# A change to a kernel

A Trainium2 kernel in raw Bass. Each change is traced through the code before it is run; then its result is given, and at the end why.

## The inputs

The reference program's inputs, by name, type and shape:

~~~text
L0_attn_query: float32 [16, 1024, 512]
L0_attn_key_param: float32 [1, 32, 512]
L0_attn_Wq: float32 [512, 512]
L0_attn_bq: float32 [512]
L0_attn_Wk: float32 [512, 512]
L0_attn_bk: float32 [512]
L0_attn_Wv: float32 [512, 512]
L0_attn_bv: float32 [512]
L0_attn_Wo: float32 [512, 512]
L0_attn_bo: float32 [512]
L0_ffn_Win: float32 [512, 64]
L0_ffn_bin_: float32 [64]
L0_ffn_W1: float32 [64, 16]
L0_ffn_b1: float32 [64, 16]
L0_ffn_W2: float32 [64, 16]
L0_ffn_b2: float32 [64]
L0_ffn_Wout: float32 [64, 512]
L0_ffn_bout: float32 [512]
~~~

## The kernel

This version passes the check below. Parts that the changes do not touch are left out, as marked.

~~~python
from contextlib import ExitStack
import concourse.bass as bass
from concourse import mybir
F32 = mybir.dt.float32
F32R = mybir.dt.float32r
BF16 = mybir.dt.bfloat16
I32 = mybir.dt.int32
ALU = mybir.AluOpType
ACT = mybir.ActivationFunctionType
AX = mybir.AxisListType
P = 128
GROUP = 4
UNROLL = 16
LOWEST = -3.0e38
EPS = 1e-5
LAG_X = 0
LAG_SCORE = 1
LAG_SIDE = 2
LAG_STEP = 3
LAG_COUNT = 4
LAG_CHECK = 8
LAG_PROB = 9
LAG_G = 21
LAG_PART = 22
LAG_XB = 22
LAG_WO = 23
LAG_NORM1 = 24
LAG_Y = 25
LAG_YT = 26
LAG_S = 27
LAG_HINGE = 30
LAG_SPLIT = 34
LAG_OUT = 34
LAG_NORM2 = 35
LAG_FINAL = 36
FILL = 3
def build_kernel(nc, query, key_param, Wq, bq, Wk, bk, Wv, bv, Wo, bo,
                 Win, bin_, W1, b1, W2, b2, Wout, bout, out):
    B, L, D = query.shape
    S = key_param.shape[1]
    M, INNER = W1.shape
    HD = Wq.shape[1]
    E = 32
    H = HD // E
    C = D // P
    TILES = B * L // P
    KH = M * INNER // P
    HPC = P // S
    SCALE = 1.0 / float(E) ** 0.5
    TOP = 8
    assert D == HD == H * S == 512 and E == S == 32 and M * 2 == P and TILES % UNROLL == 0
    HALF = L // H
# ... lines 53 to 56 left out
    with ExitStack() as ctx:
        def sb(name, shape, dt=F32):
            return ctx.enter_context(nc.sbuf_tensor(name, shape, dt))
        def sem(name):
            return ctx.enter_context(nc.semaphore(name))
        XR, YR, OR, UR, HR = 4, 16, 4, 8, 2
        GR, STAGES, SETS = 3, 2, 5
# ... lines 64 to 101 left out
        both = sb("both", [P, GROUP * P])
        split = sb("split", [P, GROUP * P], F32R)
        sum2 = sb("sum2", [P, 2])
        minus_mean2 = sb("minus_mean2", [P, 2])
        var2 = sb("var2", [P, 2])
        ve2 = sb("ve2", [P, 1])
        rstd2 = sb("rstd2", [P, 2])
        shift2 = sb("shift2", [P, 2])
        o_sb = sb("o_sb", [P, OR, D])
        A_hi = sb("A_hi", [P, C, D], F32R)
        A_lo = sb("A_lo", [P, C, D], F32R)
        G_sb = sb("G_sb", [P, GR, 6, D], F32R)
        G_parts = sb("G_parts", [P, 2, D], F32R)
        V_rep, VT_rep = pT[:, 0:H * P], pT[:, C * C * HPC * P:C * C * HPC * P + D]
        G_COLS = ((1, "raw"), (3, "raw"), (0, "raw"), (2, "raw"), (1, "hi"), (1, "lo"), (3, "hi"), (3, "lo"))
        G_dram = nc.dram_tensor("G_of_heads", [H, P, len(G_COLS) * D], F32, kind="Internal").ap()
        bias_rows = sb("bias_rows", [P, D], F32R)
        pick_c = sb("pick_c", [P, P], F32R)
        bo_row = both[0:1, :]
        Win_sb = sb("Win_sb", [P, C, P])
        Wout_hi = sb("Wout_hi", [P, D], F32R)
        Wout_lo = sb("Wout_lo", [P, D], F32R)
        second = sb("second", [P, GROUP * P], F32R)
        ones_row = second[0:1, 0:P].bitcast(F32)
        bin_sb = sb("bin_sb", [P, 1])
# ... lines 127 to 137 left out
        END = 12
# ... lines 139 to 154 left out
        banks = [ctx.enter_context(nc.psum_tensor(f"bank{i}", [P, 512], F32)) for i in range(8)]
# ... lines 156 to 159 left out
        s_store = [sem(f"s_store{i}") for i in range(OR)]
        s_xT, s_xhi, s_xlo = sem("s_xT"), sem("s_xhi"), sem("s_xlo")
        s_score, s_top, s_cum, s_cand, s_tau = sem("s_score"), sem("s_top"), sem("s_cum"), sem("s_cand"), sem("s_tau")
        s_u1, s_above, s_side, s_sums, s_sumc, s_twice, s_inv, s_step = (
            sem("s_u1"), sem("s_above"), sem("s_side"), sem("s_sums"), sem("s_sumc"), sem("s_twice"),
            sem("s_inv"), sem("s_step"))
        s_count2 = sem("s_count2")
        s_differs, s_opens, s_any, s_checked = (
            sem("s_differs"), sem("s_opens"), sem("s_any"), sem("s_checked"))
        s_u, s_uT, s_p, s_o = sem("s_u"), sem("s_uT"), sem("s_p"), sem("s_o")
        s_V, s_Vc = sem("s_V"), sem("s_Vc")
        s_vT, s_vTc, s_Gmm, s_Gev = sem("s_vT"), sem("s_vTc"), sem("s_Gmm"), sem("s_Gev")
        s_made_hi, s_made, s_made_st = sem("s_made_hi"), sem("s_made"), sem("s_made_st")
        s_phi, s_plo = sem("s_phi"), sem("s_plo")
        s_Gst = [sem(f"s_Gst{r}") for r in range(STAGES)]
        s_G = [sem(f"s_G{r}") for r in range(GR)]
        s_xr = [sem(f"s_xr{i}") for i in range(YR)]
        s_r1, s_mean1, s_var1, s_ve1, s_rstd1, s_shift1 = (
            sem("s_r1"), sem("s_mean1"), sem("s_var1"), sem("s_ve1"), sem("s_rstd1"), sem("s_shift1"))
        s_y, s_yT, s_yTc, s_s = sem("s_y"), sem("s_yT"), sem("s_yTc"), sem("s_s")
        s_sc = sem("s_sc")
        s_hinge, s_acc = sem("s_hinge"), sem("s_acc")
        s_high, s_ones = sem("s_high"), sem("s_ones")
        s_upper, s_both, s_hi, s_lo = sem("s_upper"), sem("s_both"), sem("s_hi"), sem("s_lo")
        s_f, s_r2, s_mean2, s_var2 = sem("s_f"), sem("s_r2"), sem("s_mean2"), sem("s_var2")
# ... lines 185 to 199 left out
        SLOTS = TILES + LAG_WO
        def slots(eng, slot, count=SLOTS):
            for n in range(count):
                slot(n // UNROLL, n % UNROLL)
        def in_range(turn, j, lag):
            return not isinstance(turn, int) or 0 <= turn * UNROLL + j - lag < TILES
        def pool_steps(turn, j):
            return isinstance(turn, int) and turn * UNROLL + j < LAG_WO
        def vector_finishes(turn, j):
            return turn * UNROLL + j >= TILES + FILL
        LAST = TILES - GROUP
        ENDING = (LAST - GROUP, LAST)
        FIRST_END = SLOTS - LAG_NORM2
        ON_VECTOR = LAST - 6 * GROUP
        ALONE_S = TILES - LAG_YT
        ALONE_F = TILES + UNROLL - LAG_OUT
        def s_place(i):
            return xT_ps if i >= ALONE_S else ys_ps
        def f_place(i):
            if i >= LAST - 2 * GROUP:
                return (f_ps, uT_ps, o_ps[0], o_ps[1])[i % GROUP]
            return uT_ps if i >= ALONE_F and i % 2 else f_ps
        FINAL_P = list(range(FIRST_END - 1, FIRST_END + 4))
        FINAL_V = list(range(FIRST_END + 4, TILES, 2))
        FINAL_A = list(range(FIRST_END + 5, TILES, 2))
        SQUARE_V = [*range(FIRST_END, FIRST_END + 4), TILES - 3, TILES - 1]
        SQUARE_A = [i for i in range(FIRST_END, TILES) if i not in SQUARE_V]
        UNIT_SUMS = KH // 2 + 1
        def end_col(i):
            return slice(i - FIRST_END, i - FIRST_END + 1)
        def pair_cols(n):
            return slice(2 * n, 2 * n + 2)
        def final_end(eng, i, s_done):
            if i >= FIRST_END:
                eng.wait_ge(s_shift_end, (i - FIRST_END) // 2 + 1)
                scale, shift = rstd_end[:, end_col(i)], shift_end[:, end_col(i)]
            else:
                eng.wait_ge(s_shift2, i + 1)
                scale, shift = rstd2[:, i % 2:i % 2 + 1], shift2[:, i % 2:i % 2 + 1]
            row = y_sb[:, i % YR, :]
            if eng is nc.scalar:
                op = nc.scalar.activation(row, row, ACT.Identity, bias=shift, scale=scale)
            else:
                op = eng.tensor_scalar(row, row, scale, shift, ALU.mult, ALU.add)
            op.then_inc(s_done, 1)
        def finished(eng, i):
            for s_done, tiles in ((s_final_p, FINAL_P), (s_final_v, FINAL_V), (s_final_a, FINAL_A)):
                if i in tiles:
                    eng.wait_ge(s_done, tiles.index(i) + 1)
        def store_pair(eng, i, half):
            rows = out_rows[i // H, i % H:i % H + 2, half].rearrange("h r d -> r h d")
            eng.dma_start(rows, y_sb[half * HALF:(half + 1) * HALF, i % YR:i % YR + 2, :]).then_inc(s_store_end, 16)
        SUMS = ENDING[0] // GROUP * KH
        def end_sums(g):
            return z_ps[g][0:M, :]
        def hinges(turn, j, half):
            n = turn * UNROLL + j - LAG_HINGE
            lead, q = n - n % GROUP, n % GROUP
            return [(lead, 2 * q + half)] if 0 <= lead < ENDING[0] else []
        def split_lead(turn, j):
            n = turn * UNROLL + j - LAG_SPLIT
            return n if 0 <= n < ENDING[0] and n % GROUP == 0 else None
        def split_of(lead):
            return end_split[ENDING.index(lead)] if lead in ENDING else (split[:], second[:])
        def so_far(turn, j, lag):
            n = turn * UNROLL + j - lag + 1
            return min(max(n, 0), TILES) if isinstance(n, int) else n
        blocks, spare = [{(n, c): n * C + c for n in range(C) for c in range(C)}], list(range(C * C, C * C + C))
        for _ in range(1, TILES // UNROLL):
            old = blocks[-1]
            blocks.append({(n, c): old[c - 1, n] if c else spare[n] for n in range(C) for c in range(C)})
            spare = [old[C - 1, c] for c in range(C)]
        p_blocks = pT[:].rearrange("p (b a n) -> p b a n", a=HPC, n=P)
        def block_of(i, c):
            return blocks[i // UNROLL][i % H // HPC, c]
        PARTS_MADE = (1, 3)
        PLAIN_FROM = TILES - 22
        def parts_of(i):
            chunks = PARTS_MADE[:i // UNROLL] if i < PLAIN_FROM else ()
            return sorted(chunks, key=lambda c: block_of(i, c))
        def plain_of(i):
            return [c for c in range(C) if c not in parts_of(i)]
        def parts_before(i):
            return sum(bool(parts_of(n)) for n in range(i))
        def made_of(i):
            return PARTS_MADE[i // UNROLL] if i // UNROLL < len(PARTS_MADE) else None
        def G_cols(i):
            wanted = [G_COLS.index((c, "raw")) for c in plain_of(i)]
            wanted += [G_COLS.index((c, part)) for c in parts_of(i) for part in ("hi", "lo")]
            assert max(wanted) - min(wanted) + 1 == len(wanted)
            return min(wanted), max(wanted) + 1
        def G_of(i, c, kind):
            return G_sb[:, i % GR, G_COLS.index((c, kind)) - G_cols(i)[0], :]
        def parts_rows(i):
            places = [block_of(i, c) for c in parts_of(i)]
            if len(places) == 1:
                return slice(places[0], places[0] + 1)
            return slice(places[0], places[1] + 1, places[1] - places[0])
        def turns_of(turn, j, lag, ring):
            return turn * (UNROLL // ring) + (j - lag) // ring
        def batches(turn, j, half):
            lead = j - LAG_PROB
            if lead % GROUP < 2 and in_range(turn, j, LAG_PROB):
                yield lead - lead % GROUP, 2 * (lead % GROUP) + half
        def u_of(i):
            return u_sb[:, i // GROUP % 2, :, i % GROUP, :]
        def spread(row):
            return row.unsqueeze(2).broadcast_to([P, H, S])
        def by_head(row):
            return row.rearrange("p (h s) -> p h s", h=H)
        PIECES = H * C
        FIRST_UNIT = 5
        def pieces(turn, j):
            unit = turn * UNROLL + j - FIRST_UNIT
            return range(HPC * unit, HPC * unit + HPC) if 0 <= unit < PIECES // HPC else range(0)
        def piece(k):
            return k // (HPC * C), k // HPC % C, k % HPC
        def group_of(turn, i):
            return turn * (UNROLL // GROUP) + i // GROUP
        FIRST_LOADS, WLOADS = 5, 18
        IDLE_PASSES = (2, 3)
        FILLS = 10 + S
        CONSTS = FILLS + 4
        @block.sync
        def _(sp):
# ... lines 325 to 337 left out
            for j in range(2):
# ... lines 339 to 346 left out
                ]
            sp.wait_ge(s_zero, 1)
            for n, (dst, src) in enumerate(loads):
                if n == FIRST_LOADS:
                    for i in range(XR):
                        sp.dma_start(x_sb[:, i, :], x_tiles[0, i]).then_inc(s_x[i], 16)
                s_load = (s_kp, s_wk, s_wq, s_bias, s_bias)[n] if n < FIRST_LOADS else s_wload
                sp.dma_start(dst, src, allow_slow_non_contiguous=True).then_inc(s_load, 16)
            assert len(loads) == FIRST_LOADS + WLOADS
            LAG_STORE = LAG_FINAL + 2
            AHEAD = 2
            LAG_MADE = LAG_WO + 1
            def slot(turn, j):
                base = turn * UNROLL
                n = base + j + AHEAD
                if XR <= n < TILES:
                    sp.wait_ge(s_xT, n - XR + 1)
                    sp.dma_start(x_sb[:, n % XR, :], x_tiles[n // UNROLL, n % UNROLL]).then_inc(s_x[n % XR], 16)
                for k in pieces(turn, j - 2):
                    heads, c, a = piece(k)
                    if a < HPC - 1:
                        continue
                    r = k // HPC % STAGES
                    sp.wait_ge(s_Gev, k + 1)
                    for n in range(HPC):
                        places = G_dram[HPC * heads + n].rearrange("(a s) n -> s a n", s=S)
                        col = G_COLS.index((c, "raw"))
                        sp.dma_start(places[:, :, col * D:(col + 1) * D],
                                     y_sb[n * S:(n + 1) * S, r * HPC:(r + 1) * HPC, :]).then_inc(s_Gst[r], 16)
                if in_range(turn, j, LAG_G):
                    i = base + j - LAG_G
                    h = i % H
                    if i < H and h % HPC == 0:
                        for r in range(STAGES):
                            sp.wait_ge(s_Gst[r], 16 * HPC * (h // HPC + 1) * (C // STAGES))
                    if i >= H and made_of(i - H) is not None:
                        sp.wait_ge(s_made_st, 16 * (i - H + 1))
                    if i >= GR:
                        sp.wait_ge(s_o, i - GR + 1)
                        if made_of(i - GR) is not None:
                            sp.wait_ge(s_made, i - GR + 1)
                    first, last = G_cols(i)
                    sp.dma_start(G_sb[:, i % GR, 0:last - first].bitcast(F32).rearrange("p c n -> p (c n)"),
                                 G_dram[h, :, first * D:last * D]).then_inc(s_G[i % GR], 16)
                if in_range(turn, j, LAG_MADE) and made_of(base + j - LAG_MADE) is not None:
                    i = base + j - LAG_MADE
                    col = G_COLS.index((made_of(i), "hi"))
                    sp.wait_ge(s_made, i + 1)
                    sp.dma_start(G_dram[i % H, :, col * D:(col + 2) * D],
                                 G_parts[:].bitcast(F32).rearrange("p c n -> p (c n)")).then_inc(s_made_st, 16)
                if in_range(turn, j, LAG_XB):
                    i = j - LAG_XB
                    if base + i == 0:
                        for r in range(STAGES):
                            sp.wait_ge(s_Gst[r], 16 * (PIECES // STAGES))
                    halves = [x_rows[turn + i // H, i % H, half] for half in range(2)]
                    if not isinstance(turn, int) or base + i >= YR:
                        sp.wait_ge(s_final, base + i - YR + 1)
                    for half in range(2):
                        sp.dma_start(y_sb[half * HALF:(half + 1) * HALF, i % YR, :], halves[half]).then_inc(
                            s_xr[i % YR], 16)
                if in_range(turn, j, LAG_STORE):
# ... lines 409 to 411 left out
                    if base + i >= FIRST_END:
                        if i % 2:
                            finished(sp, base + i - 1)
                            finished(sp, base + i)
                            for half in (1, 0) if base + i < TILES - 1 else (1,):
                                store_pair(sp, base + i - 1, half)
                        return
                    if base + i == FIRST_END - 1:
                        place = y_sb[:, i % YR, :]
                        finished(sp, base + i)
                    else:
                        sp.wait_ge(s_final, base + i + 1)
                    for half in (1, 0):
                        sp.dma_start(halves[half], place[half * HALF:(half + 1) * HALF, :]).then_inc(
                                         s_store[i % OR], 16)
            slots(sp, slot, TILES + LAG_STORE)
            for r in range(OR):
                sp.wait_ge(s_store[r], 32 * (FIRST_END // OR))
            sp.wait_ge(s_store_end, 16 * END)
        @block.gpsimd
        def _(pool):
# ... lines 433 to 449 left out
            nc.gpsimd.memset(go_on[:, :, 0:1], 0.0).then_inc(s_const, 1)
            for n, row in enumerate((0, E)):
                pool.wait_ge(s_const, FILLS + 2 + n)
                nc.gpsimd.memset(pick_c[row:row + 1, :].bitcast(F32), 1.0).then_inc(s_const, 1)
            pool.wait_ge(s_wload, 16 * WLOADS)
            pool.wait_ge(s_const, CONSTS)
            def mean(t0, par, s_rows, total, s_mean, minus_mean, s_shift):
                if not isinstance(t0, int) or t0 >= 3:
                    pool.wait_ge(s_shift, t0 - 2)
                pool.wait_ge(s_rows, t0)
                nc.gpsimd.tensor_tensor(minus_mean[:, par:par + 1], total[:, par:par + 1], per_row[:],
                                        ALU.mult).then_inc(s_mean, 1)
            def norm(t0, par, s_var, var, s_ve, ve, s_mean, minus_mean, s_rstd, rstd, s_shift, shift, s_used):
                if not isinstance(t0, int) or t0 >= 2:
                    pool.wait_ge(s_rstd, t0 - 1)
                pool.wait_ge(s_var, t0)
                nc.gpsimd.tensor_scalar(ve[:], var[:, par:par + 1], 1.0 / D, EPS, ALU.mult, ALU.add).then_inc(s_ve, 1)
                if not isinstance(t0, int) or t0 >= 3:
                    pool.wait_ge(s_used, t0 - 2)
                    pool.wait_ge(s_shift, t0 - 2)
                pool.wait_ge(s_ve, t0)
                nc.gpsimd.tensor_tensor(rstd[:, par:par + 1], ve[:], minus_half[:], ALU.pow).then_inc(s_rstd, 1)
                pool.wait_ge(s_mean, t0)
                pool.wait_ge(s_rstd, t0)
                nc.gpsimd.tensor_tensor(shift[:, par:par + 1], minus_mean[:, par:par + 1], rstd[:, par:par + 1],
                                        ALU.mult).then_inc(s_shift, 1)
            def fold(s_in, t1, row, s_out):
                halves = by_head(row[:]).rearrange("p h (a s) -> p h a s", a=2)
                pool.wait_ge(s_in, t1)
                nc.gpsimd.tensor_tensor(halves[:, :, 0, :], halves[:, :, 0, :], halves[:, :, 1, :],
                                        ALU.add).then_inc(s_out, 1)
            def slot(turn, j):
# ... lines 482 to 500 left out
                lead = split_lead(turn, j)
                if lead is not None and lead < ON_VECTOR:
                    pool.wait_ge(s_upper, lead // GROUP + 1)
                    nc.gpsimd.tensor_tensor(both[0:M, :], acc[0:M, :], both[0:M, :], ALU.add).then_inc(s_both, 1)
                    pool.wait_ge(s_hi, lead // GROUP + 1)
                    nc.gpsimd.tensor_tensor(split[M:P, :], both[0:M, :], split[0:M, :].bitcast(F32),
                                            ALU.subtract).then_inc(s_lo, 1)
                    pool.wait_ge(s_lo, lead // GROUP + 1)
                if in_range(turn, j, LAG_PART) and parts_of(base + j - LAG_PART):
                    i = base + j - LAG_PART
                    rows = p_blocks[:, parts_rows(i), i % HPC, :]
                    hi, lo = (part[:, i % 2, 0:len(parts_of(i)) * P].rearrange("p (c n) -> p c n", n=P)
                              for part in (part_hi, part_lo))
                    pool.wait_ge(s_p, i // UNROLL * UNROLL + 3 * GROUP + i % H // HPC + 1)
                    pool.wait_ge(s_o, i - 1)
                    nc.gpsimd.tensor_copy(hi, rows).then_inc(s_phi, 1)
                    pool.wait_ge(s_phi, parts_before(i) + 1)
                    nc.gpsimd.tensor_tensor(lo, rows, hi.bitcast(F32), ALU.subtract).then_inc(s_plo, 1)
                if in_range(turn, j, LAG_WO) and made_of(base + j - LAG_WO) is not None:
                    i = base + j - LAG_WO
                    plain = G_of(i, made_of(i), "raw").bitcast(F32)
                    pool.wait_ge(s_G[i % GR], 16 * (i // GR + 1))
                    if i > 0:
                        pool.wait_ge(s_made_st, 16 * i)
                    nc.gpsimd.tensor_copy(G_parts[:, 0, :], plain).then_inc(s_made_hi, 1)
                    pool.wait_ge(s_made_hi, i + 1)
                    nc.gpsimd.tensor_tensor(G_parts[:, 1, :], plain, G_parts[:, 0, :].bitcast(F32),
                                            ALU.subtract).then_inc(s_made, 1)
                if in_range(turn, j, LAG_NORM1):
                    i = j - LAG_NORM1
                    mean(base + i + 1, i % 2, s_r1, sum1, s_mean1, minus_mean1, s_shift1)
                if in_range(turn, j, LAG_NORM2):
                    i = j - LAG_NORM2
                    mean(base + i + 1, i % 2, s_r2, sum2, s_mean2, minus_mean2, s_shift2)
                if in_range(turn, j, LAG_STEP) and pool_steps(turn, j):
                    i = j - LAG_STEP
                    pool.wait_ge(s_step, base + i + 1)
                    if not isinstance(base, int) or base + i >= UR:
                        pool.wait_ge(s_uT, base + (i - i % GROUP) - UR + GROUP)
                    nc.gpsimd.tensor_tensor(u_of(i), by_head(u_raw[:, i % 2, :]), spread(step[:]),
                                            ALU.subtract).then_inc(s_u, 1)
                if in_range(turn, j, LAG_SIDE):
                    i = j - LAG_SIDE
                    fold(s_side, base + i + 1, side, s_foldc)
                    fold(s_above, base + i + 1, above, s_folds)
            slots(pool, slot)
            def norm1(i):
                norm(i + 1, i % 2, s_var1, var1, s_ve1, ve1, s_mean1, minus_mean1, s_rstd1, rstd1, s_shift1, shift1, s_y)
            def mean_pair(n):
                cols = pair_cols(n)
                pool.wait_ge(s_r2, FIRST_END + 2 * n + 2)
                nc.gpsimd.tensor_tensor(minus_mean_end[:, cols], sum_end[:, cols], per_row[:].broadcast_to([P, 2]),
                                        ALU.mult).then_inc(s_mean_end, 1)
            def norm_pair(n):
                cols = pair_cols(n)
                for i in (FIRST_END + 2 * n, FIRST_END + 2 * n + 1):
                    if i in SQUARE_V:
                        pool.wait_ge(s_sq_v, SQUARE_V.index(i) + 1)
                    else:
                        pool.wait_ge(s_sq_a, SQUARE_A.index(i) + 1)
                nc.gpsimd.tensor_scalar(ve_end[:, cols], var_end[:, cols], 1.0 / D, EPS, ALU.mult,
                                        ALU.add).then_inc(s_ve_end, 1)
# ... lines 563 to 569 left out
            def final(n):
                final_end(nc.gpsimd, FINAL_P[n], s_final_p)
# ... lines 572 to 595 left out
        W_BY_VECTOR = (0, 2)
        @block.tensor
        def _(pe):
            def transpose_x(turn, j):
                base, i = turn * UNROLL, j - LAG_X
                pe.wait_ge(s_x[i % XR], 16 * (turns_of(turn, j, LAG_X, XR) + 1))
                if not isinstance(turn, int) or base + i >= 1:
                    pe.wait_ge(s_xhi, base + i)
                    pe.wait_ge(s_xlo, base + i)
                for c in range(C):
                    mm = nc.tensor.transpose(xT_ps[:, c * P:(c + 1) * P], x_sb[:, i % XR, c * P:(c + 1) * P],
                                             ident[:])
                mm.then_inc(s_xT, 1)
            def idle_passes(count):
                for n in range(count):
                    nc.tensor.matmul(banks[7][:, 0:2 * P], acc[:, 0:P], acc[:, 0:2 * P], start=True, stop=True)
            def weights_t(c):
                for d in range(C):
                    mm = nc.tensor.transpose(W_ps[c][:, d * P:(d + 1) * P], Wq_sb[:, d, c * P:(c + 1) * P], ident[:])
                mm.then_inc(s_WqT, 1)
# ... lines 616 to 643 left out
            transpose_x(0, 0)
            pe.wait_ge(s_WqTa, C - len(W_BY_VECTOR))
            pe.wait_ge(s_WqTv, len(W_BY_VECTOR))
            for c in range(C):
                for k in range(C):
                    mm = nc.tensor.matmul(W_ps[c][:, k * P:(k + 1) * P], WqT[:, k, c * P:(c + 1) * P], K_blk[:, k, :],
                                          start=True, stop=True)
                mm.then_inc(s_A, 1)
            def three_pass(ps, hi, lo, w_hi, w_lo, start, first):
                for c in range(C):
                    if first:
                        pe.wait_ge(s_ready, c + 1)
                    nc.tensor.matmul(ps[:], hi[:, c, :], w_hi[:, c, :], start=start and c == 0, stop=False)
                    nc.tensor.matmul(ps[:], hi[:, c, :], w_lo[:, c, :], start=False, stop=False)
                    mm = nc.tensor.matmul(ps[:], lo[:, c, :], w_hi[:, c, :], start=False, stop=(c == C - 1))
                return mm
# ... lines 660 to 662 left out
                    mm = nc.tensor.matmul(o[:], p_blocks[:, block_of(i, c), i % HPC, :], G_of(i, c, "raw").bitcast(F32),
                                          start=(c == plain[0]), stop=(not in_parts and c == plain[-1]))
# ... lines 665 to 668 left out
                    nc.tensor.matmul(o[:], hi, G_of(i, c, "hi"), start=False, stop=False)
                    nc.tensor.matmul(o[:], hi, G_of(i, c, "lo"), start=False, stop=False)
                    mm = nc.tensor.matmul(o[:], lo, G_of(i, c, "hi"), start=False, stop=(c == in_parts[-1]))
                return mm
            def units_t(turn, j):
                base = turn * UNROLL
                i = j - LAG_YT
                pe.wait_ge(s_y, base + i + 1)
                if base + i >= 1:
                    pe.wait_ge(s_yTc, base + i)
                    if s_place(base + i - 1) is ys_ps:
                        pe.wait_ge(s_sc, base + i)
                for c in range(C):
                    mm = nc.tensor.transpose(ys_ps[:, c * P:(c + 1) * P], y_sb[:, i % YR, c * P:(c + 1) * P],
                                             ident[:])
                mm.then_inc(s_yT, 1)
# ... lines 685 to 698 left out
            def feed_forward(turn, j):
# ... lines 700 to 711 left out
                elif base + i >= 1:
                    pe.wait_ge(s_r2, base + i - 1 if base + i > ALONE_F else base + i)
                if base + i == ALONE_F + 1:
                    pe.wait_ge(s_p, TILES)
                here = slice(i % GROUP * P, (i % GROUP + 1) * P)
                f, (parts, high) = f_place(base + i), split_of(base + i - i % GROUP)
                nc.tensor.matmul(f[:], parts[:, here], Wout_hi[:], start=True, stop=False)
                nc.tensor.matmul(f[:], high[:, here], Wout_lo[:], start=False, stop=True).then_inc(s_f, 1)
            def probabilities(turn, j, half):
                for lead, b in batches(turn, j, half):
                    base = turn * UNROLL
                    if b == 0:
                        pe.wait_ge(s_checked, group_of(turn, lead) + 1)
                    if not isinstance(turn, int) or base + lead + b >= 1:
                        pe.wait_ge(s_p, base + lead + b)
                    for a in range(HPC):
                        mm = nc.tensor.transpose(
                            uT_ps[:, a * P:(a + 1) * P],
                            u_sb[:, lead // GROUP % 2, HPC * b + a].rearrange("p g s -> p (g s)"), ident[:])
                    mm.then_inc(s_uT, 1)
            def slot(turn, j):
# ... lines 733 to 735 left out
                if in_range(turn, j, LAG_SCORE):
# ... lines 737 to 744 left out
                    nc.tensor.matmul(z[:], pick_c[:], bias_rows[:], start=True, stop=False)
                    three_pass(z, xT_hi, xT_lo, A_hi, A_lo, start=False, first=base + i == 0).then_inc(s_score, 1)
                lead = j - LAG_CHECK
                if lead % GROUP == 0 and in_range(turn, j, LAG_CHECK):
# ... lines 749 to 751 left out
                    nc.tensor.matmul(uT_ps[0:1, 0:GROUP], ones_col[:], differs[:], start=True,
                                     stop=True).then_inc(s_opens, 1)
                if in_range(turn, j, LAG_YT):
                    units_t(turn, j)
                probabilities(turn, j, 0)
                if in_range(turn, j, LAG_WO):
# ... lines 758 to 760 left out
                    if isinstance(turn, int) and base + i == 0:
                        pe.wait_ge(s_Gev, PIECES)
                    pe.wait_ge(s_G[(base + i) % GR], 16 * ((base + i) // GR + 1))
                    if not isinstance(turn, int) or base + i >= 2:
                        pe.wait_ge(s_r1, base + i - 1)
# ... lines 766 to 771 left out
                if turn == 0 and j in (1, 2):
# ... lines 773 to 776 left out
                    if j == 2:
                        nc.tensor.matmul(G_ps[1][:], ones_row, bv_row, start=False, stop=True).then_inc(s_V, 1)
                if turn == 0 and j in (3, 4):
                    if j == 3:
# ... lines 781 to 786 left out
                for k in pieces(turn, j):
# ... lines 788 to 795 left out
                    nc.tensor.matmul(G_ps[a][:], VT_rep[rows, heads * P:(heads + 1) * P], Wo_sb[rows, c, :],
                                     start=not with_bo, stop=True).then_inc(s_Gmm, 1)
            slots(pe, slot)
            def unit_sum(g, k):
                pe.wait_ge(s_hinge, SUMS + g * KH + k + 1)
                nc.tensor.matmul(end_sums(g), w2_rows[:, k, :], hinge[:, k % HR, :], start=(k == 1),
                                 stop=False).then_inc(s_kmm, 1)
            def add_acc(g):
                pe.wait_ge(s_acc, SUMS + (g + 1) * KH // 2)
                nc.tensor.matmul(end_sums(g), both_halves, acc[:], start=False,
                                 stop=True).then_inc(s_kmm, 1)
            def at(i, lag):
                return 0, i + lag
# ... lines 809 to 838 left out
        def _(act):
# ... lines 840 to 860 left out
            def probabilities(turn, j, half):
                for lead, b in batches(turn, j, half):
                    base = turn * UNROLL
                    its_turn, c = divmod((base + lead) // GROUP, C)
                    act.wait_ge(s_uT, base + lead + b + 1)
                    if its_turn > (0 if c else 1):
                        act.wait_ge(s_o, (its_turn - 1) * H + c * HPC)
                    nc.scalar.activation(p_blocks[:, blocks[its_turn][b, c]].rearrange("p a n -> p (a n)"), uT_ps[:],
                                         ACT.Relu).then_inc(s_p, 1)
            def square(turn, j, lag, s_mean, s_before, n_before, minus_mean, s_ve, var, s_var):
                i = j - lag
                t0 = turn * UNROLL + i + 1
                act.wait_ge(s_mean, t0)
                if not isinstance(t0, int) or t0 >= 3:
                    act.wait_ge(s_ve, t0 - 2)
                if not isinstance(n_before, int) or n_before > 0:
                    act.wait_ge(s_before, n_before)
                nc.scalar.activation(unread[:], y_sb[:, i % YR, :], ACT.Square,
                                     bias=minus_mean[:, i % 2:i % 2 + 1], scale=1.0,
                                     accum_out=var[:, i % 2:i % 2 + 1]).then_inc(s_var, 1)
            def copy_s(i):
                act.wait_ge(s_s, i + 1)
                if i == 0:
                    act.wait_ge(s_ready, C + 2)
                    act.wait_ge(s_c, 5)
                if i >= 2 * GROUP:
                    act.wait_ge(s_hinge, (i // GROUP - 1) * KH)
                nc.scalar.activation(s_sb[:, i // GROUP % 2, i % GROUP * P:(i % GROUP + 1) * P], s_place(i)[:, 0:P],
                                     ACT.Identity, bias=bin_sb[:]).then_inc(s_sc, 1)
            def copy_yT(i):
                act.wait_ge(s_yT, i + 1)
                if i >= 1:
                    act.wait_ge(s_s, i)
                nc.scalar.copy(yT[:].rearrange("p c n -> p (c n)"), ys_ps[:]).then_inc(s_yTc, 1)
            def make_hinge(turn, j, half):
                for lead, k in hinges(turn, j, half):
                    g = lead // GROUP
                    if k == 0:
                        act.wait_ge(s_sc, lead + GROUP)
                    if lead > 0 or k >= HR:
                        act.wait_ge(s_acc, g * KH + k - HR + 1)
                    nc.scalar.activation(hinge[:, k % HR, :], s_sb[:, g % 2, :], ACT.Relu,
                                         bias=b1c[:, k:k + 1], scale=w1c[:, k:k + 1]).then_inc(s_hinge, 1)
# ... lines 904 to 991 left out
            def end_hinge(g, k):
                n = g * KH + k
                if k == 0:
                    act.wait_ge(s_sc, ENDING[g] + GROUP)
                if k % HR == 0:
                    act.wait_ge(s_acc, SUMS + n // HR if n >= HR else SUMS - 1)
                elif n >= HR:
                    act.wait_ge(s_kmm, g * UNIT_SUMS + k // HR if k >= HR else UNIT_SUMS)
                else:
                    act.wait_ge(s_acc, SUMS)
                nc.scalar.activation(hinge[:, k % HR, :], s_sb[:, ENDING[g] // GROUP % 2, :], ACT.Relu,
                                     bias=b1c[:, k:k + 1], scale=w1c[:, k:k + 1]).then_inc(s_hinge, 1)
            def round_sum(g):
                parts, high = end_split[g]
                act.wait_ge(s_kmm, (g + 1) * UNIT_SUMS)
                act.wait_ge(s_ones, 2)
                nc.scalar.copy(parts[0:M, :], end_sums(g)).then_inc(s_hi, 1)
            def round_again(g):
                parts, high = end_split[g]
                act.wait_ge(s_hi, ENDING[g] // GROUP + 1)
                nc.scalar.copy(high[0:M, :], parts[0:M, :].bitcast(F32)).then_inc(s_high, 1)
            def square_end(i):
                n = SQUARE_A.index(i)
                act.wait_ge(s_mean_end, (i - FIRST_END) // 2 + 1)
                if n > 0:
                    act.wait_ge(s_sq_a, n)
                else:
                    act.wait_ge(s_var1, TILES)
                nc.scalar.activation(unread[:], y_sb[:, i % YR, :], ACT.Square, bias=minus_mean_end[:, end_col(i)],
                                     scale=1.0, accum_out=var_end[:, end_col(i)]).then_inc(s_sq_a, 1)
# ... lines 1022 to 1059 left out
        def _(dve):
            def rest_of_x(i):
                dve.wait_ge(s_xhi, i + 1)
                nc.vector.tensor_tensor(
                    xT_lo[:].rearrange("p c n -> p (c n)"), xT_ps[:],
                    xT_hi[:].bitcast(F32).rearrange("p c n -> p (c n)"), ALU.subtract
                ).then_inc(s_xlo, 1)
            dve.wait_ge(s_const, CONSTS)
            def weights(c):
                dve.wait_ge(s_WqT, c + 1)
                nc.vector.tensor_copy(WqT[:, c, :], W_ps[c][:]).then_inc(s_WqTv, 1)
# ... lines 1071 to 1081 left out
            nc.vector.tensor_tensor(bias_rows[E:E + 1, :], c_full, bias_rows[0:1, :].bitcast(F32),
                                    ALU.subtract).then_inc(s_c, 1)
            for c in range(C):
                dve.wait_ge(s_Ahi, c + 1)
                nc.vector.scalar_tensor_tensor(A_lo[:, c, :], W_ps[c][:], SCALE,
                                               A_hi[:, c, :].bitcast(F32), ALU.mult, ALU.subtract).then_inc(s_ready, 1)
            next8 = cum
            def sort_tile(par, q):
# ... lines 1090 to 1117 left out
            def residual(t1, ps, s_prod, other, s_other, n_other, rows, total, s_mean, s_rows):
                dve.wait_ge(s_prod, t1)
                dve.wait_ge(s_other, n_other)
                if not isinstance(t1, int) or t1 >= 3:
                    dve.wait_ge(s_mean, t1 - 2)
                nc.vector.scalar_tensor_tensor(rows, ps[:], 0.0, other, ALU.add, ALU.add,
                                               accum_out=total).then_inc(s_rows, 1)
            def make_y(i):
                dve.wait_ge(s_y, i)
                dve.wait_ge(s_shift1, i + 1)
                nc.vector.tensor_scalar(y_sb[:, i % YR, :], y_sb[:, i % YR, :], rstd1[:, i % 2:i % 2 + 1],
                                        shift1[:, i % 2:i % 2 + 1], ALU.mult, ALU.add).then_inc(s_y, 1)
            def lower_half(row):
                return by_head(row[:])[:, :, 0:S // 2]
            def slot(turn, j):
# ... lines 1133 to 1143 left out
                if in_range(turn, j, LAG_STEP):
# ... lines 1145 to 1149 left out
                    dve.wait_ge(s_sumc, t1)
                    nc.vector.tensor_scalar(twice[:], sum_side[:], float(S), 2.0, ALU.add, ALU.max).then_inc(s_twice, 1)
                if in_range(turn, j, LAG_NORM1):
                    i = j - LAG_NORM1
# ... lines 1154 to 1175 left out
                if late is not None and late >= ON_VECTOR:
                    dve.wait_ge(s_hi, late // GROUP + 1)
                    nc.vector.tensor_tensor(split[M:P, :], both[0:M, :], split[0:M, :].bitcast(F32),
                                            ALU.subtract).then_inc(s_lo, 1)
                if in_range(turn, j, LAG_Y) and vector_finishes(turn, j):
                    make_y(base + j - LAG_Y)
# ... lines 1182 to 1199 left out
                if base + j == LAG_Y:
# ... lines 1201 to 1204 left out
                    nc.vector.tensor_tensor(Wout_lo[0:M, :], Wout_sb[0:M, :], Wout_hi[0:M, :].bitcast(F32),
                                            ALU.subtract).then_inc(s_ready, 1)
                    dve.wait_ge(s_c, 3)
                    nc.vector.tensor_copy(Wout_lo[M:M + 1, :], rounded.bitcast(F32)).then_inc(s_c, 1)
                    nc.vector.tensor_tensor(Wout_lo[M + E:M + E + 1, :], bout_row, rounded.bitcast(F32),
                                            ALU.subtract).then_inc(s_c, 1)
                if checks:
                    g = group_of(turn, lead)
                    dve.wait_ge(s_opens, g + 1)
                    dve.wait_ge(s_u, so_far(turn, j, LAG_STEP))
                    nc.vector.tensor_reduce(open_any[:], uT_ps[0:1, 0:GROUP], AX.X, ALU.max).then_inc(s_any, 1)
                if in_range(turn, j, LAG_SCORE):
                    i = j - LAG_SCORE
# ... lines 1218 to 1248 left out
                if in_range(turn, j, LAG_SCORE):
                    i = j - LAG_SCORE
                    dve.wait_ge(s_cand, base + i + 1)
                    nc.vector.tensor_reduce(tau[:], cum[:], AX.X, ALU.max).then_inc(s_tau, 1)
                    dve.wait_ge(s_tau, base + i + 1)
                    if not isinstance(base, int) or base + i >= 2:
                        dve.wait_ge(s_u, base + i - 1)
                    nc.vector.tensor_tensor(by_head(u_raw[:, i % 2, :]), by_head(z_ps[i % 2][:]),
                                            spread(tau[:]), ALU.subtract).then_inc(s_u1, 1)
            def hinge_step(turn, j, half):
                for lead, k in hinges(turn, j, half):
# ... lines 1260 to 1271 left out
            def residual_end(i):
                dve.wait_ge(s_f, i + 1)
                dve.wait_ge(s_yT, i + 1)
                nc.vector.scalar_tensor_tensor(y_sb[:, i % YR, :], f_place(i)[:], 0.0, y_sb[:, i % YR, :], ALU.add,
                                               ALU.add, accum_out=sum_end[:, end_col(i)]).then_inc(s_r2, 1)
            def square_end(i):
                n = SQUARE_V.index(i)
                dve.wait_ge(s_mean_end, (i - FIRST_END) // 2 + 1)
                if n > 0:
                    dve.wait_ge(s_sq_v, n)
                nc.vector.scalar_tensor_tensor(side[:], y_sb[:, i % YR, :], minus_mean_end[:, end_col(i)],
                                               y_sb[:, i % YR, :], ALU.add, ALU.mult,
                                               accum_out=var_end[:, end_col(i)]).then_inc(s_sq_v, 1)
# ... lines 1285 to 1297 left out
            def rest_of_sum(g):
                parts = end_split[g][0]
                dve.wait_ge(s_hi, ENDING[g] // GROUP + 1)
                nc.vector.tensor_tensor(parts[M:P, :], end_sums(g), parts[0:M, :].bitcast(F32),
                                        ALU.subtract).then_inc(s_lo, 1)
            def copy_yT(i):
                dve.wait_ge(s_yT, i + 1)
                dve.wait_ge(s_s, i)
                nc.vector.tensor_copy(yT[:].rearrange("p c n -> p (c n)"), ys_ps[:]).then_inc(s_yTc, 1)
# ... lines 1307 to 1345 left out
_INS = ['query', 'key_param', 'Wq', 'bq', 'Wk', 'bk', 'Wv', 'bv', 'Wo', 'bo']
_FFN = ['Win', 'bin_', 'W1', 'b1', 'W2', 'b2', 'Wout', 'bout']
_NAMES = ['L0_attn_' + n for n in _INS] + ['L0_ffn_' + n for n in _FFN]
_OUTS = [((16, 1024, 512), 'float32')]
def kernel(**inputs):
# ... lines 1351 to 1356 left out
    for name in _NAMES:
        a = _np.ascontiguousarray(inputs[name])
        arrays[f"in_{name}_dram"] = a
        args.append(nc.dram_tensor(f"in_{name}_dram", a.shape, _mybir.dt.from_np(a.dtype), kind="ExternalInput").ap())
    for i, (shape, dtype) in enumerate(_OUTS):
        dt = _mybir.dt.from_np(_np.dtype(dtype))
        args.append(nc.dram_tensor(f"out_{i}_dram", shape, dt, kind="ExternalOutput").ap())
# ... lines 1364 to 1368 left out
~~~

## The check

Each version is built for the chip and then run in the instruction-level simulator with its race detector on. The run must end, and the outputs must be finite and agree with the reference within bounds. A version can fail by a data race, a semaphore race, a deadlock, NaN or inf, wrong values, a read of memory that it has not written, or a refusal by the build. The simulator fills memory that was never written with NaN and refuses most reads of bytes that still belong to an earlier tile.

## Change 1, to the kernel above

~~~diff
--- before.py
+++ after.py
@@ -111,7 +111,7 @@
         A_hi = sb("A_hi", [P, C, D], F32R)
         A_lo = sb("A_lo", [P, C, D], F32R)
         G_sb = sb("G_sb", [P, GR, 6, D], F32R)
-        G_parts = sb("G_parts", [P, 2, D], F32R)
+        G_hi = sb("G_hi", [P, 2, D], F32R)
         V_rep, VT_rep = pT[:, 0:H * P], pT[:, C * C * HPC * P:C * C * HPC * P + D]
         G_COLS = ((1, "raw"), (3, "raw"), (0, "raw"), (2, "raw"), (1, "hi"), (1, "lo"), (3, "hi"), (3, "lo"))
         G_dram = nc.dram_tensor("G_of_heads", [H, P, len(G_COLS) * D], F32, kind="Internal").ap()
@@ -283,6 +283,13 @@
             return sum(bool(parts_of(n)) for n in range(i))
         def made_of(i):
             return PARTS_MADE[i // UNROLL] if i // UNROLL < len(PARTS_MADE) else None
+        MADE_HI, MADE_LO = 4, 5
+        def made_hi(i):
+            return G_sb[:, i % GR, MADE_HI, :] if i < H else G_hi[:, i % 2, :]
+        def made_lo(i):
+            return G_sb[:, i % GR, MADE_LO, :]
+        def made_stores(n):
+            return 16 * (min(n, H) + 2 * max(n - H, 0))
         def G_cols(i):
             wanted = [G_COLS.index((c, "raw")) for c in plain_of(i)]
             wanted += [G_COLS.index((c, part)) for c in parts_of(i) for part in ("hi", "lo")]
@@ -356,6 +363,19 @@
             LAG_STORE = LAG_FINAL + 2
             AHEAD = 2
             LAG_MADE = LAG_WO + 1
+            def G_loads(n):
+                return [i for i, early in ((n - LAG_G - 1, False), (n - LAG_G, True))
+                        if 0 <= i < TILES and early == (i >= len(PARTS_MADE) * H + GR)]
+            def store_made(i):
+                col = G_COLS.index((made_of(i), "hi"))
+                if i < H:
+                    sp.dma_start(G_dram[i % H, :, col * D:(col + 2) * D],
+                                 G_sb[:, i % GR, MADE_HI:MADE_LO + 1].bitcast(F32).rearrange("p c n -> p (c n)")
+                                 ).then_inc(s_made_st, 16)
+                else:
+                    for n, part in enumerate((made_hi(i), made_lo(i))):
+                        sp.dma_start(G_dram[i % H, :, (col + n) * D:(col + n + 1) * D],
+                                     part.bitcast(F32)).then_inc(s_made_st, 16)
             def slot(turn, j):
                 base = turn * UNROLL
                 n = base + j + AHEAD
@@ -373,27 +393,22 @@
                         col = G_COLS.index((c, "raw"))
                         sp.dma_start(places[:, :, col * D:(col + 1) * D],
                                      y_sb[n * S:(n + 1) * S, r * HPC:(r + 1) * HPC, :]).then_inc(s_Gst[r], 16)
-                if in_range(turn, j, LAG_G):
-                    i = base + j - LAG_G
+                if in_range(turn, j, LAG_MADE) and made_of(base + j - LAG_MADE) is not None:
+                    i = base + j - LAG_MADE
+                    sp.wait_ge(s_made, i + 1)
+                    store_made(i)
+                for i in G_loads(base + j):
                     h = i % H
                     if i < H and h % HPC == 0:
                         for r in range(STAGES):
                             sp.wait_ge(s_Gst[r], 16 * HPC * (h // HPC + 1) * (C // STAGES))
-                    if i >= H and made_of(i - H) is not None:
-                        sp.wait_ge(s_made_st, 16 * (i - H + 1))
                     if i >= GR:
                         sp.wait_ge(s_o, i - GR + 1)
                         if made_of(i - GR) is not None:
-                            sp.wait_ge(s_made, i - GR + 1)
+                            sp.wait_ge(s_made_st, made_stores(i - GR + 1))
                     first, last = G_cols(i)
                     sp.dma_start(G_sb[:, i % GR, 0:last - first].bitcast(F32).rearrange("p c n -> p (c n)"),
                                  G_dram[h, :, first * D:last * D]).then_inc(s_G[i % GR], 16)
-                if in_range(turn, j, LAG_MADE) and made_of(base + j - LAG_MADE) is not None:
-                    i = base + j - LAG_MADE
-                    col = G_COLS.index((made_of(i), "hi"))
-                    sp.wait_ge(s_made, i + 1)
-                    sp.dma_start(G_dram[i % H, :, col * D:(col + 2) * D],
-                                 G_parts[:].bitcast(F32).rearrange("p c n -> p (c n)")).then_inc(s_made_st, 16)
                 if in_range(turn, j, LAG_XB):
                     i = j - LAG_XB
                     if base + i == 0:
@@ -518,14 +533,10 @@
                     nc.gpsimd.tensor_tensor(lo, rows, hi.bitcast(F32), ALU.subtract).then_inc(s_plo, 1)
                 if in_range(turn, j, LAG_WO) and made_of(base + j - LAG_WO) is not None:
                     i = base + j - LAG_WO
-                    plain = G_of(i, made_of(i), "raw").bitcast(F32)
                     pool.wait_ge(s_G[i % GR], 16 * (i // GR + 1))
-                    if i > 0:
-                        pool.wait_ge(s_made_st, 16 * i)
-                    nc.gpsimd.tensor_copy(G_parts[:, 0, :], plain).then_inc(s_made_hi, 1)
-                    pool.wait_ge(s_made_hi, i + 1)
-                    nc.gpsimd.tensor_tensor(G_parts[:, 1, :], plain, G_parts[:, 0, :].bitcast(F32),
-                                            ALU.subtract).then_inc(s_made, 1)
+                    if i >= 2:
+                        pool.wait_ge(s_made_st, made_stores(i - 1))
+                    nc.gpsimd.tensor_copy(made_hi(i), G_of(i, made_of(i), "raw").bitcast(F32)).then_inc(s_made_hi, 1)
                 if in_range(turn, j, LAG_NORM1):
                     i = j - LAG_NORM1
                     mean(base + i + 1, i % 2, s_r1, sum1, s_mean1, minus_mean1, s_shift1)
@@ -543,6 +554,11 @@
                     i = j - LAG_SIDE
                     fold(s_side, base + i + 1, side, s_foldc)
                     fold(s_above, base + i + 1, above, s_folds)
+                if in_range(turn, j, LAG_WO) and made_of(base + j - LAG_WO) is not None:
+                    i = base + j - LAG_WO
+                    pool.wait_ge(s_made_hi, i + 1)
+                    nc.gpsimd.tensor_tensor(made_lo(i), G_of(i, made_of(i), "raw").bitcast(F32),
+                                            made_hi(i).bitcast(F32), ALU.subtract).then_inc(s_made, 1)
             slots(pool, slot)
             def norm1(i):
                 norm(i + 1, i % 2, s_var1, var1, s_ve1, ve1, s_mean1, minus_mean1, s_rstd1, rstd1, s_shift1, shift1, s_y)
~~~

### Trace

1. The hunks in order.
 - `G_parts` becomes `G_hi`, same shape [P, 2, D].
 - New helpers `made_hi`, `made_lo`, `made_stores` over `G_sb` columns 4 and 5, `G_hi` and the counts of `s_made_st`.
 - Sync: new `G_loads` and `store_made`; loads move from lag 21 to lag 22 for i < 35.
 - Sync slot: the store of made parts moves before the load; the wait on `made_of(i - H)` goes; the `s_made` wait before a load becomes an `s_made_st` wait.
 - Pool: the high copy goes to `made_hi(i)`, with `made_stores(i - 1)` in place of `16 * i`.
 - Pool: the subtraction moves to the end of the slot and writes `made_lo(i)`.

2. Constants: L=1024, D=512, S=32, so H=16, C=4, HPC=4, TILES=128, GR=3. `made_of` gives chunk 1 for i=0..15, chunk 3 for 16..31, then None. `G_cols`: i<16 gives (0,4); 16..31 gives raw 1..3 plus columns 4 and 5, so (1,6); 32..105 gives (2,8); from 106, (0,4).

3. Do the parts share columns with loaded data? Tiles 0..15 load ring columns 0..3, so 4 and 5 are free. Tiles 16..31 load 0..4; the high part goes to `G_hi[:, i % 2, :]` and the low part to column 5, which is free. `G_of(i, made_of(i), "raw")` is index 0-0 for i<16 and 1-1 for 16..31, so it is column 0, loaded in both. Shapes are [P, D] throughout. Closed by `G_cols`.

4. Is every tile loaded once? At n=55 the candidates are 33 (late form, accepted) and 34 (needs `i >= 35`, rejected). At n=56, 34 is accepted and 35 is accepted early, in that order. At n=148 tile 127 loads. Sync runs 166 slots. No gap, no repeat.

5. Are DRAM columns right? Tile 0 stores columns 4:6 in the order hi, lo from adjacent `MADE_HI:MADE_LO + 1`. Tile 16 has col 6 and two stores of D columns, at 6 and 7. `made_stores(n)` gives 16 per tile up to 16, then 32: `made_stores(17)`=288, matching 16 stores plus 2. The totals are right.

6. The removed DRAM wait: load 16 reads columns 4 and 5 stored by tile 0. It now waits `made_stores(14)`, which counts tiles 0..13. Load 34 waits `made_stores(32)`=768, the total of all stores; loads from 35 on follow on the same queue, after that wait was passed. By count, reads are covered.

7. Does a cycle of waits arise? Sync slot i+22 waits `s_made` for tile i-2, made in Pool slot i+21. That Pool work needs load i-2 (Sync slot i+20) and stores up to i-4 (Sync slot i+20). The mean there concerns tile i-3, whose G was loaded earlier. Later x loads sit at the top of the slot and run two tiles ahead. No cycle appears in the printed lines; several waits of Pool and the PE are left out.

8. Now the meaning of the `s_made_st` waits, since all stores share one semaphore. In the old code Pool waited `s_made_st, 16 * i` before making tile i, and Sync issued store i only after `s_made, i + 1`. So store i was issued only when store i-1 had fully landed: one store in flight, every threshold exact.

9. The new code: Pool waits `made_stores(i - 1)` only for i >= 2. Tile 0 and tile 1 are made with no such wait. Sync slot 24 issues store 0 after `s_made` >= 1. Load 2 in the same slot has i < GR and no wait on stores. Slot 25 waits `s_made` >= 2 and issues store 1. Does anything between make store 0 land first? Tile 1 needs `s_G[1]` and `s_made_hi`; neither depends on store 0. The other Sync wait before store 1 (`s_xT`) does not concern it. So stores 0 and 1 are both in flight, each adding 16 to `s_made_st`.

10. The next wait: load 3, in slot 25 right after store 1, runs `sp.wait_ge(s_made_st, made_stores(1))`, that is 16. Store 0 can supply the 16, or store 1, or 8 from each. The Trainium skill, in "DMA: Bandwidth & Descriptors", says a DMA posts its 16 as separate engine completions, that completion is not FIFO per issuing engine, and that two DMAs in flight on one semaphore can let the earlier one's threshold pass before it has landed. Being on one queue does not close this. Pool's wait for tile 2 has the same threshold, 16, after `lo` of tile 1 may already have released store 1.

11. Could the bytes be harmless? Load 3 writes columns 0:4 of ring place 0, while store 0 reads 4:6, so that load alone does not collide. But Pool relies on the same kind of count: `made_hi(3)` overwrites `G_sb[:, 0, 4]`, which store 0 reads, after `made_stores(2)`=32. Stores 0, 1 and, once Pool's wait of 16 has been passed ambiguously, store 2 may all contribute to 32. Load 16 writes 0:5 of place 1, which overlaps column 4 still read by store 13, behind `made_stores(14)` with store 14 already issued. So the ambiguous waits stand before writes to bytes that the stores read.

12. Middle trips with two stores per tile: load 20 waits `made_stores(18)`=320; stores of tile 18 were issued just before in the slot, so four DMAs (tiles 17 and 18) can feed the wait. Load 34, after the stores of tile 32's absence, waits 768, the full total, which is exact.

13. Remaining places. `made_lo` waits `s_made_hi, i + 1`, and Pool alone increments that, so the cross-instruction read is ordered. Load i no longer waits `s_made` itself, but store i-3 was issued on Sync after `s_made` reached i-2, which closes the Pool reads of column 0. Operands are SBUF on Pool, legal. SBUF size is unchanged.

14. Weighing: layout, counts, load schedule and DRAM columns agree. The fault is that dropping the one-store-at-a-time chain leaves `s_made_st` shared by two or more DMAs in flight while waits name intermediate thresholds, first at value 16 around tiles 1 to 3. The forecast is a semaphore race; a data race on `G_sb` columns 4 and 5 would be its consequence. The remaining doubt is whether the detector treats DMAs of one queue as ordered.

Verdict before the run: it fails with a semaphore race (chance of passing: 22 in 100).

### Result

The version failed with a semaphore race.

~~~text
SemaphoreRace: SP (I-227) waits for semaphore $141 s_made_st >= 16, which can be met by SP (I-217) (incremented it to 16) and also by SP (I-224) (incremented it to 32): on hardware the wait may pass after either.
~~~

## Trying a fix

Steps 9 and 10 found it: I-217 is the store of tile 0, I-224 that of tile 1, and I-227 the wait for 16 before load 3. A semaphore per tile parity makes each count exact, since Pool makes tile i only after store i - 2 landed.

~~~diff
--- before.py
+++ after.py
@@ -170,5 +170,6 @@
         s_V, s_Vc = sem("s_V"), sem("s_Vc")
         s_vT, s_vTc, s_Gmm, s_Gev = sem("s_vT"), sem("s_vTc"), sem("s_Gmm"), sem("s_Gev")
-        s_made_hi, s_made, s_made_st = sem("s_made_hi"), sem("s_made"), sem("s_made_st")
+        s_made_hi, s_made = sem("s_made_hi"), sem("s_made")
+        s_made_st = [sem(f"s_made_st{r}") for r in range(2)]
         s_phi, s_plo = sem("s_phi"), sem("s_plo")
         s_Gst = [sem(f"s_Gst{r}") for r in range(STAGES)]
@@ -289,6 +290,7 @@
         def made_lo(i):
             return G_sb[:, i % GR, MADE_LO, :]
-        def made_stores(n):
-            return 16 * (min(n, H) + 2 * max(n - H, 0))
+        def wait_stored(eng, i):
+            n = i // 2 + 1
+            eng.wait_ge(s_made_st[i % 2], 16 * (min(n, H // 2) + 2 * max(n - H // 2, 0)))
         def G_cols(i):
             wanted = [G_COLS.index((c, "raw")) for c in plain_of(i)]
@@ -372,9 +374,9 @@
                     sp.dma_start(G_dram[i % H, :, col * D:(col + 2) * D],
                                  G_sb[:, i % GR, MADE_HI:MADE_LO + 1].bitcast(F32).rearrange("p c n -> p (c n)")
-                                 ).then_inc(s_made_st, 16)
+                                 ).then_inc(s_made_st[i % 2], 16)
                 else:
                     for n, part in enumerate((made_hi(i), made_lo(i))):
                         sp.dma_start(G_dram[i % H, :, (col + n) * D:(col + n + 1) * D],
-                                     part.bitcast(F32)).then_inc(s_made_st, 16)
+                                     part.bitcast(F32)).then_inc(s_made_st[i % 2], 16)
             def slot(turn, j):
                 base = turn * UNROLL
@@ -406,5 +408,5 @@
                         sp.wait_ge(s_o, i - GR + 1)
                         if made_of(i - GR) is not None:
-                            sp.wait_ge(s_made_st, made_stores(i - GR + 1))
+                            wait_stored(sp, i - GR)
                     first, last = G_cols(i)
                     sp.dma_start(G_sb[:, i % GR, 0:last - first].bitcast(F32).rearrange("p c n -> p (c n)"),
@@ -536,5 +538,5 @@
                     pool.wait_ge(s_G[i % GR], 16 * (i // GR + 1))
                     if i >= 2:
-                        pool.wait_ge(s_made_st, made_stores(i - 1))
+                        wait_stored(pool, i - 2)
                     nc.gpsimd.tensor_copy(made_hi(i), G_of(i, made_of(i), "raw").bitcast(F32)).then_inc(s_made_hi, 1)
                 if in_range(turn, j, LAG_NORM1):
~~~

Store i follows s_made of tile i, which follows Pool's wait for store i - 2, so no later increment can fill an earlier threshold. Load i waits for store i - 3, so Sync has passed every store through i - 3, the DRAM reads included. The per-parity counts run 16 to 128, then by 32. One more semaphore, a left-out use of s_made_st or a hidden data race remain as risks, all judged small. Chance of passing: 88 in 100.

The patched version passed the check.

The run confirms that thresholds split by tile parity satisfy the check; the patched version was not run on a chip. It is a cure: no wait gained a later store, up to two tiles' stores may still be in flight, and only one semaphore is added. The forecast's "Load i waits for store i - 3" holds for loads 3 to 34; later loads have no such wait and follow them on Sync.

## Why change 1 failed

The rule, from the message and the DMA page of the Trainium skill: a wait must not be satisfiable by completions that it does not count, unless these are ordered after the wait or after the increments it counts; one semaphore per in-flight slot is a way to get this. Before the change, Pool's `pool.wait_ge(s_made_st, 16 * i)` kept one store in flight.

On a chip, partial counts of two tiles' stores can add up to a threshold while one engine is still behind. Within one ring a later write comes after an earlier read, but nothing is ordered across engines. So load 16, which overwrites column 4 of place 1, could meet a read of store 13 only if another engine carried that read, which the 128 partitions of both DMAs do not suggest.

The trace in hindsight. The forecast was right. Steps 9 and 10 decided it. Too weak, in step 6: `made_stores(32)` = 16·(16 + 2·16) = 768 is right, but "now waits `made_stores(14)`, which counts tiles 0..13. ... By count, reads are covered" rests on the count alone, and by step 10 a count is no proof that a given store landed. Step 11 overstates `made_hi(3)`: Pool also waits there for `s_G[0]` to reach 32, the whole of load 3, which Sync issued after store 0 on the same queue. Where both DMAs use the same engines, as their 128 partitions suggest, the reads of store 0 are over by then. Step 12: "320; stores of tile 18 were issued just before" holds: for load 20, i - GR + 1 = 18, and `made_stores(18)` = 16·(16 + 2·2) = 320. The detector doubt of step 14 is settled: one queue did not make the two stores ordered. In the patched version no store later than the tile a wait names can fill its threshold, and the check passes.

To carry over. When a change lets a second DMA be issued before the first one's completion is awaited, check every intermediate threshold on their shared semaphore; totals that agree do not show which DMA landed.
